# Splitting the last layer-norm tiles onto the GpSimd engine and re-spacing the norm, weight-store and high/low steps around the adjacency phase

A Trainium2 kernel in raw Bass, reviewed for correctness before it was run.

## The reference

~~~python
import numpy as np
import jax
import jax.numpy as jnp
def _softmax(x, axis=-1):
    return jax.nn.softmax(x, axis=axis)
def _gelu(x):
    return jax.nn.gelu(x, approximate=True)
def _silu(x):
    return jax.nn.silu(x)
def _sigmoid(x):
    return jax.nn.sigmoid(x)
def _layernorm(x, axis=-1, eps=1e-05):
    m = jnp.mean(x, axis=axis, keepdims=True)
    v = jnp.var(x, axis=axis, keepdims=True)
    return (x - m) / jnp.sqrt(v + eps)
def _scatter_add(tgt, idx, src, axis=0):
    return tgt.at[idx].add(src)
def _segment_sum(src, seg, n):
    return jax.ops.segment_sum(src, seg, n)
kernel_name = 'mk_adj_ffn_d1_adj_r2_6eced2'
def setup_inputs(seed: int=0):
    np.random.seed(seed)
    _w = jnp.asarray
    def _rec_inputs():
        import jax
        import jax.numpy as jnp
        _gk = jax.random.key(seed)
        x = 7.22e-05 + 1 * jax.random.normal(jax.random.fold_in(_gk, 1), (2048, 512), jnp.float32)
        _a = jax.random.bernoulli(jax.random.fold_in(_gk, 2), 0.00390625, (2048, 2048))
        _a = jnp.logical_or(_a, jnp.swapaxes(_a, -1, -2))
        _a = jnp.logical_or(_a, jnp.eye(2048, dtype=bool))
        _af = _a.astype(jnp.float32)
        _d = jnp.maximum(_af.sum(-1), 1.0) ** (-0.5)
        _af = _af * _d[..., :, None] * _d[..., None, :]
        adj = _af
        return (x, adj)
    x, adj = _rec_inputs()
    def _L0_gnn_setup():
        import jax, jax.numpy as jnp
        import numpy as np
        N = 4096
        D = 512
        def adjacent_mat(adj):
            adj = adj + jnp.eye(adj.shape[0], dtype=adj.dtype)
            deg = jnp.sum(adj, axis=1)
            dinv = jnp.where(deg > 0, deg ** (-0.5), 0.0).astype(adj.dtype)
            return dinv[:, None] * adj * dinv[None, :]
        key = jax.random.key(seed)
        k1, k2 = jax.random.split(key)
        x = jax.random.normal(k1, (N, D), dtype=jnp.float32)
        Coefficient2 = 1e-08 * jnp.ones((N, N), dtype=jnp.float32)
        A = jax.random.uniform(k2, (N, N), dtype=jnp.float32)
        return {'x': x, 'Coefficient2': Coefficient2, 'A': A}
    _L0_gnn_all = _L0_gnn_setup()
    _L0_gnn_in = {k: v for k, v in _L0_gnn_all.items() if k in ()}
    del _L0_gnn_all
    def _L0_ffn_setup():
        import jax, jax.numpy as jnp
        import numpy as np
        D_MODEL = 512
        EXPERT_DIM = 1024
        N_EXPERTS = 8
        LN_EPS = 1e-05
        def _bit_quant(W):
            scale = jnp.clip(jnp.mean(jnp.abs(W), axis=-1, keepdims=True), 1e-05, None)
            w_q = jnp.clip(jnp.round(W / scale), -1.0, 1.0) * scale
            return W + jax.lax.stop_gradient(w_q - W)
        key = jax.random.key(seed)
        ks = jax.random.split(key, 7)
        x = jax.random.normal(ks[0], (4, 1024, D_MODEL), dtype=jnp.float32)
        shared_w1 = jax.random.normal(ks[1], (EXPERT_DIM, D_MODEL), dtype=jnp.float32) / np.sqrt(EXPERT_DIM)
        shared_w2 = jax.random.normal(ks[2], (D_MODEL, EXPERT_DIM), dtype=jnp.float32) / np.sqrt(D_MODEL)
        expert_w1 = jax.random.normal(ks[3], (N_EXPERTS, EXPERT_DIM, D_MODEL), dtype=jnp.float32) / np.sqrt(EXPERT_DIM)
        expert_w2 = jax.random.normal(ks[4], (N_EXPERTS, D_MODEL, EXPERT_DIM), dtype=jnp.float32) / np.sqrt(D_MODEL)
        router_w = 0.02 * jax.random.normal(ks[5], (N_EXPERTS, D_MODEL), dtype=jnp.float32)
        ln_gamma = jnp.ones((D_MODEL,), dtype=jnp.float32)
        ln_beta = jnp.zeros((D_MODEL,), dtype=jnp.float32)
        return {'x': x, 'shared_w1': shared_w1, 'shared_w2': shared_w2, 'expert_w1': expert_w1, 'expert_w2': expert_w2, 'router_w': router_w, 'ln_gamma': ln_gamma, 'ln_beta': ln_beta}
    _L0_ffn_all = _L0_ffn_setup()
    _L0_ffn_in = {k: v for k, v in _L0_ffn_all.items() if k in ('shared_w1', 'shared_w2', 'expert_w1', 'expert_w2', 'router_w', 'ln_gamma', 'ln_beta')}
    del _L0_ffn_all
    return {'x': x, 'adj': adj, 'L0_ffn_shared_w1': _L0_ffn_in['shared_w1'], 'L0_ffn_shared_w2': _L0_ffn_in['shared_w2'], 'L0_ffn_expert_w1': _L0_ffn_in['expert_w1'], 'L0_ffn_expert_w2': _L0_ffn_in['expert_w2'], 'L0_ffn_router_w': _L0_ffn_in['router_w'], 'L0_ffn_ln_gamma': _L0_ffn_in['ln_gamma'], 'L0_ffn_ln_beta': _L0_ffn_in['ln_beta']}
def reference(x, adj, L0_ffn_shared_w1, L0_ffn_shared_w2, L0_ffn_expert_w1, L0_ffn_expert_w2, L0_ffn_router_w, L0_ffn_ln_gamma, L0_ffn_ln_beta):
    import jax
    import jax.numpy as jnp
    def _L0_gnn_ref(x, Coefficient2, A):
        import jax, jax.numpy as jnp
        import numpy as np
        N = 4096
        D = 512
        def adjacent_mat(adj):
            adj = adj + jnp.eye(adj.shape[0], dtype=adj.dtype)
            deg = jnp.sum(adj, axis=1)
            dinv = jnp.where(deg > 0, deg ** (-0.5), 0.0).astype(adj.dtype)
            return dinv[:, None] * adj * dinv[None, :]
        A_c = jax.lax.stop_gradient(A)
        adj = adjacent_mat((A_c + A_c.T) * 0.5)
        y = Coefficient2 @ adj
        y = y @ x
        return y
    def _L0_ffn_ref(x, shared_w1, shared_w2, expert_w1, expert_w2, router_w, ln_gamma, ln_beta):
        import jax, jax.numpy as jnp
        import numpy as np
        D_MODEL = 512
        EXPERT_DIM = 1024
        N_EXPERTS = 8
        LN_EPS = 1e-05
        def _bit_quant(W):
            scale = jnp.clip(jnp.mean(jnp.abs(W), axis=-1, keepdims=True), 1e-05, None)
            w_q = jnp.clip(jnp.round(W / scale), -1.0, 1.0) * scale
            return W + jax.lax.stop_gradient(w_q - W)
        mu = jnp.mean(x, axis=-1, keepdims=True)
        var = jnp.mean(jnp.square(x - mu), axis=-1, keepdims=True)
        h = (x - mu) / jnp.sqrt(var + LN_EPS) * ln_gamma + ln_beta
        sw1, sw2 = (_bit_quant(shared_w1), _bit_quant(shared_w2))
        shared_out = jax.nn.silu(jnp.einsum('btd,fd->btf', h, sw1)) @ sw2.T
        probs = jax.nn.softmax(h @ router_w.T, axis=-1)
        top_prob = jnp.max(probs, axis=-1)
        top_idx = jnp.argmax(probs, axis=-1)
        ew1, ew2 = (_bit_quant(expert_w1), _bit_quant(expert_w2))
        h1 = jax.nn.silu(jnp.einsum('btd,efd->ebtf', h, ew1))
        eo = jnp.einsum('ebtf,edf->ebtd', h1, ew2)
        gate = jax.nn.one_hot(top_idx, N_EXPERTS, dtype=h.dtype) * top_prob[..., None]
        routed_out = jnp.einsum('ebtd,bte->btd', eo, gate)
        return shared_out + routed_out
    x = x + _L0_gnn_ref(_layernorm(x, axis=-1), adj, adj)
    x = x + _L0_ffn_ref(_layernorm(x, axis=-1)[None], L0_ffn_shared_w1, L0_ffn_shared_w2, L0_ffn_expert_w1, L0_ffn_expert_w2, L0_ffn_router_w, L0_ffn_ln_gamma, L0_ffn_ln_beta)[0]
    return x
_drawn_inputs = setup_inputs
def setup_inputs(seed=0):
    import zlib
    import numpy as np
    out = dict(_drawn_inputs(seed))
    spreads = {'L0_ffn_ln_gamma': (1.0, 0.2), 'L0_ffn_ln_beta': (0.0, 0.284)}
    factors = {}
    for name, (base, spread) in spreads.items():
        noise = np.random.default_rng([zlib.crc32(name.encode()), seed]).standard_normal(out[name].shape)
        drawn = base * np.exp(spread * noise) if base else spread * noise
        out[name] = jnp.asarray(drawn.astype(out[name].dtype))
    for name, factor in factors.items():
        out[name] = (out[name] * factor).astype(out[name].dtype)
    return out
~~~

## The kernel before

This version passed the check below.

Parts that the change does not touch are left out, as marked.

~~~python
from contextlib import ExitStack
import concourse.bass as bass
from concourse import mybir
ALU = mybir.AluOpType
ACT = mybir.ActivationFunctionType
F32 = mybir.dt.float32
F16 = mybir.dt.float16
BF16 = mybir.dt.bfloat16
I32 = mybir.dt.int32
AX_X = mybir.AxisListType.X
ds = bass.ds
P = 128
N = 2048
D = 512
F = 1024
E = 8
UNITS = E + 1
NT = N // P
DB = D // P
FB = F // P
EPS = 1e-5
QMIN = 1e-5
Z_GROUPS = [(0, 8, (0, 1, 2, 3, 4, 5, 6, 7)), (8, 4, (0, 1, 2, 3)), (12, 4, (0, 1, 4, 5))]
Y_GROUPS = [(0, 6), (6, 6), (12, 4)]
G0_COLS = Z_GROUPS[0][1] * P
REST = N - G0_COLS
UNROLL = 4
A_SCALE = 256.0
U_SCALE = 16.0
CHUNK = 1024
CHUNKS = UNITS * F * D // (P * CHUNK)
ROUNDS = 4
ROUND_STEPS = 2 * NT // ROUNDS
EARLY = 6
EARLY_W1 = 2
EARLY0 = CHUNKS - ROUNDS * EARLY
MACROS = 12
STEPS = len(Y_GROUPS) * NT // MACROS
IDLE = 8
MIXED = 4
ROUTED_TILES = N // P + E - 1
TILES = NT + ROUTED_TILES
BASE_W = D + 1
RING = 4
AHEAD = RING - 1
PAD = N
def build(nc, x, adj, adj_t, w1, w2, router_t, gamma, beta, out):
    with ExitStack() as ctx:
        def sb(name, shape, dt):
            return ctx.enter_context(nc.sbuf_tensor(name, shape, dt))
        def sem(name):
            return ctx.enter_context(nc.semaphore(name))
        x1_dram = nc.dram_tensor("x1_scratch", [N, D], F32, kind="Internal").ap()
        h_dram = nc.dram_tensor("h_scratch", [N + P, 2 * D], F16, kind="Internal").ap()
        base_dram = nc.dram_tensor("base_scratch", [N + P, BASE_W], F32, kind="Internal").ap()
        s2_dram = nc.dram_tensor("s2_scratch", [UNITS, D], F32, kind="Internal").ap()
# ... lines 57 to 60 left out
        HALF = REST // 2
# ... lines 62 to 78 left out
        HL = Y_GROUPS[0][1] * P
# ... lines 80 to 153 left out
        bank = [ctx.enter_context(nc.psum_tensor(f"bank{i}", [P, 512], F32)) for i in range(8)]
# ... lines 155 to 255 left out
        DEG = 3
        XOPS = 3 * UNROLL + 1
        LN_OPS = 3
        WOPS = 3
        EARLY_CHUNKS = ROUNDS * EARLY + 2 * EARLY_W1
        def slot_count(n, b):
            return (n - b) * 8
        def early_count(rnd):
            return EARLY if rnd < 2 else EARLY + EARLY_W1
        def early(rnd, s):
            if isinstance(rnd, int) and rnd < 2:
                return EARLY * rnd + s, 2, EARLY0 + EARLY * rnd + s
# ... lines 268 to 279 left out
        def _(sp):
            sp.dma_start(xhat[:, 0:UNROLL, :], x_t[:, 0:UNROLL, :]).then_inc(x_in[0], 16)
            def load_a(j, s, first):
                if not first:
                    sp.wait_ge(slo_ok, j - 3)
# ... lines 285 to 326 left out
            for rnd in range(ROUNDS):
                for s in range(early_count(rnd)):
                    load_early(rnd, s)
            def macro(g, m, first):
                c0, nc_ = Y_GROUPS[g][0] * P, Y_GROUPS[g][1] * P
                for s in range(STEPS):
# ... lines 333 to 345 left out
            for g in range(3):
                m0 = g * NT // STEPS
                macro(g, m0, g == 0)
                with sp.Fori(m0 + 1, m0 + NT // STEPS) as m:
                    macro(g, m, False)
            for b in range(2):
# ... lines 352 to 354 left out
            def load_shared(n, b):
                sp.wait_ge(h_stored[b], slot_count(n, b) + 16)
                sp.dma_start(hrow[:, b, :], h_dram[ds(n * P, P), :]).then_inc(hrow_in[b], 16)
            def load_base(n, b):
# ... lines 359 to 375 left out
            for n in range(2, AHEAD + 3):
                next_shared(n, n % 2)
            with sp.Fori(1, (NT - AHEAD - 1) // 2) as i:
                for b in range(2):
                    next_shared(2 * i + b + AHEAD + 1, b)
# ... lines 381 to 383 left out
            sp.wait_ge(unit_ok, 1)
            with sp.Fori(0, ROUTED_TILES // 2) as i:
                for b in range(2):
                    u = sp.value_load(unit[0:1, ds(NT + 2 * i + b, 1)], min_val=0, max_val=UNITS - 1)
# ... lines 388 to 391 left out
            sp.dma_start(s2bc[:, 0, :], s2_dram[ds(u, 1), :].to_broadcast([P, D])).then_inc(s2_in[0], 16)
        @block.gpsimd
        def _(pool):
            def pool_wait(s, value):
                pool.wait_ge(s, value)
                pool.sem_inc(pool_waits, 1)
            nc.gpsimd.memset(ident[:], 0.0).then_inc(const0, 1)
            nc.gpsimd.memset(ident2[:], 0.0).then_inc(const0, 1)
            nc.gpsimd.memset(ones[:], 1.0).then_inc(const0, 1)
            pool.wait_ge(const0, 3)
            nc.gpsimd.affine_select(out=ident[:], in_=ident[:], compare_op=ALU.not_equal, fill=1.0, base=0,
                                    pattern=[[-1, P]], channel_multiplier=1).then_inc(consts, 1)
            nc.gpsimd.affine_select(out=ident2[:], in_=ident2[:], compare_op=ALU.not_equal, fill=2.0 * A_SCALE,
                                    base=0, pattern=[[-1, P]], channel_multiplier=1).then_inc(consts, 1)
            nc.gpsimd.affine_select(out=tri[:], in_=ones[:], compare_op=ALU.is_gt, fill=0.0, base=0,
                                    pattern=[[1, P]], channel_multiplier=-1).then_inc(consts, 1)
            nc.gpsimd.memset(unit[:, 0:NT], 0).then_inc(consts, 1)
            nc.gpsimd.memset(power[:, :], -0.5).then_inc(consts, 1)
            pool.wait_ge(consts, 5)
            def x_root(batch):
                pool.wait_ge(xv_ok, batch + 1)
                nc.gpsimd.tensor_tensor(r4[:, 1, :], r4[:, 0, :], power[:, :], ALU.pow).then_inc(xr_ok, 1)
            def sum_rest(i, s):
                pool.wait_ge(a_loaded[s], 16 * i + 16)
                pool.wait_ge(t_loaded[s % 2], 32 * i + 16 * (s // 2) + 16)
                nc.gpsimd.tensor_tensor(a_in[:, s, G0_COLS:N], a_in[:, s, G0_COLS:N], t_in[:, s % 2, G0_COLS:N],
                                        ALU.add).then_inc(rest_ok, 1)
            def round_roots(i, last):
                for s in range(UNROLL):
                    if s < UNROLL - 1:
                        sum_rest(i, s + 1)
                    elif not last:
                        sum_rest(i + 1, 0)
                    pool.wait_ge(deg_ok, UNROLL * i + s + 1)
                    nc.gpsimd.tensor_tensor(dv[:, s % 2, 3:4], dv[:, s % 2, 2:3], power[:, 0:1],
                                            ALU.pow).then_inc(deg_root, 1)
                if not last:
                    x_root(i + 1)
            x_root(0)
            sum_rest(0, 0)
            with pool.Fori(0, NT // UNROLL - 1) as i:
                round_roots(i, False)
            round_roots(NT // UNROLL - 1, True)
            def norm_pair(t):
                for r in range(2):
                    pool.wait_ge(ln_var, t + r + 1)
                    nc.gpsimd.tensor_tensor(rb[:, :, 1], rb[:, :, 0], power[:, 0:2], ALU.pow).then_inc(ln_root, 1)
                for b in range(2):
                    pool.wait_ge(ln_normed, t + b + 1)
                    nc.gpsimd.tensor_tensor(xb[:, b, :], xb[:, b, :], gb[:, 0, :], ALU.mult).then_inc(h_seq, 1)
                    pool.wait_ge(h_seq, t + b + 1)
                    nc.gpsimd.tensor_tensor(xb[:, b, :], xb[:, b, :], gb[:, 1, :], ALU.add).then_inc(h_ok, 1)
                for b in range(2):
                    pool.wait_ge(hhi_ok, t + b + 1)
                    nc.gpsimd.tensor_tensor(hb[:, b, D:2 * D], xb[:, b, :], hb[:, b, 0:D],
                                            ALU.subtract).then_inc(hlo_ok, 1)
                for b in range(2):
                    pool_wait(hlo_ok, t + b + 1)
                    pool.dma_start(h_dram[ds((t + b) * P, P), :], hb[:, b, :]).then_inc(h_stored[b], 16)
            pool.wait_ge(small_in, 48)
            with pool.Fori(0, NT // 2) as i:
                norm_pair(2 * i)
            pool.wait_ge(hlo_ok, NT)
            nc.gpsimd.iota(lane_no, pattern=[[1, P]], base=0, channel_multiplier=0,
                           allow_small_or_imprecise_dtypes=True).then_inc(route_consts, 1)
            nc.gpsimd.iota(tile_no, pattern=[[1, ROUTED_TILES]], base=0, channel_multiplier=0,
                           allow_small_or_imprecise_dtypes=True).then_inc(route_consts, 1)
            nc.gpsimd.iota(tok_pad, pattern=[[P, NT]], base=-PAD, channel_multiplier=1,
                           allow_small_or_imprecise_dtypes=True).then_inc(route_consts, 1)
            for b in range(2):
                pool.wait_ge(h_stored[b], 16 * NT // 2)
            pool.wait_ge(x1_stored, 48)
            nc.gpsimd.memset(zero_row, 0.0).then_inc(zero_ok, 1)
            pool.wait_ge(zero_ok, 1)
            pool.dma_start(h_dram[N:N + P, :], zero_row[:, 0:D].bitcast(F16)).then_inc(pads_stored, 16)
            pool.dma_start(base_dram[N:N + P, :], zero_row).then_inc(pads_stored, 16)
            pool.wait_ge(pads_stored, 32)
            pool.wait_ge(lst_ok, 1)
            pool.wait_ge(tr2_ok, NT)
            def tokens(n, b, use):
                at_ = idx[:, 2 * use + b:2 * use + b + 1]
                nc.gpsimd.tensor_copy(at_, lst[:, ds(n - NT, 1)]).then_inc(idx_ok[use], 1)
                pool_wait(idx_ok[use], n - NT + 1)
                return bass.IndirectOffsetOnAxis(ap=at_, axis=0)
# ... lines 476 to 498 left out
            gather_h(NT + 2, 0)
            with pool.Fori(0, (ROUTED_TILES - 3) // 2) as i:
                for b in range(2):
                    turn(NT + 2 * i + b, b)
# ... lines 503 to 509 left out
        def _(act):
            def split_s(j, b, first):
                act.wait_ge(sum_ok, j + 1)
                if not (first and j < 2):
                    act.wait_ge(p1_step, j - 1)
                    act.wait_ge(deg_ok, j - 1)
# ... lines 516 to 521 left out
            for s in range(UNROLL):
                split_s(s, s, True)
            with act.Fori(1, NT // UNROLL) as i:
                for s in range(UNROLL):
                    split_s(UNROLL * i + s, s, False)
            def z_high(g):
                t0, count, banks = Z_GROUPS[g]
                act.wait_ge(z_acc, g + 1)
                for k in range(count):
                    nc.scalar.activation(z_hi[:, t0 + k, :], acc[banks[k]], ACT.Copy,
                                         scale=dinvz[:, t0 + k:t0 + k + 1]).then_inc(zhi_ok, 1)
            def sums(chunk, b, src, first=False):
                q, kind, c = chunk
                if not first:
                    act.wait_ge(tern_ok, q - 1)
                for a in range(2):
                    if not (isinstance(q, int) and q == 0 and a == 0):
                        act.wait_ge(abs_ok, 2 * q + a)
                    nc.scalar.activation(junk[:, :], src[:, a * D:(a + 1) * D], ACT.Abs,
                                         accum_out=asum[:, b, a:a + 1]).then_inc(abs_ok, 1)
            def store_w(chunk, b):
                q, kind, c = chunk
                act.wait_ge(tr_ok, q + 1)
                dst = w1t if kind == 1 else w2t
                nc.scalar.activation(dst[:, ds(c * CHUNK, CHUNK)], pst[b], ACT.Copy).then_inc(wt_ok, 1)
            act.wait_ge(dinvz_ok, 1)
            z_high(0)
            LAG = 3
            def early_round(rnd):
                for s in range(early_count(rnd)):
                    q = early(rnd, s)[0]
                    if q >= LAG:
                        store_w(early(rnd, s - LAG) if s >= LAG else early(rnd - 1, s - LAG + early_count(rnd - 1)),
                                (q - LAG) % 2)
                    act.wait_ge(early_loaded[q % 3], 16 * (q // 3) + 16)
                    sums(early(rnd, s), q % 2, raw_early[q % 3], q < 2)
            early_round(0)
            early_round(1)
            z_high(1)
            early_round(2)
            early_round(3)
            def high(g, J, b, first=False):
                nc_ = Y_GROUPS[g][1] * P
                act.wait_ge(at_loaded[b], 8 * (J - b) + 16)
                if not first:
                    act.wait_ge(p2_step, J - 1)
                nc.scalar.activation(hl[:, b, 0, 0:nc_], at[:, b, 0:nc_], ACT.Copy, scale=A_SCALE).then_inc(athi_ok, 1)
            def macro(g, m, first, norm_t=None, x1_from=None):
                for s in range(STEPS):
                    b = s % 2
                    if not (first and s < 2) and (s != 1 or x1_from is None):
                        high(g, STEPS * m + s, b)
                    past = g == 2 and not (isinstance(m, int) and m == IDLE)
                    mm = m - past
                    if s >= LAG:
                        if not (isinstance(m, int) and m == IDLE):
                            store_w(later(g, mm, s - LAG), (s - LAG) % 2)
                    elif first:
                        store_w(early(ROUNDS - 1, s - LAG + early_count(ROUNDS - 1)), (s - LAG) % 2)
                    elif not (isinstance(m, int) and m == IDLE + 1):
                        store_w(later(g, mm - 1, s - LAG + STEPS), (s - LAG) % 2)
                    if not (isinstance(m, int) and m == IDLE):
                        act.wait_ge(raw_loaded[b], 32 * mm + 16 * (s // 2) + 16)
                        sums(later(g, mm, s), b, raw[:, b, :])
                    if s == 0 and norm_t is not None:
                        for e in range(2):
                            h_high(norm_t + e, e)
                    if s == 0 and x1_from is not None:
                        high(g, STEPS * m + 1, 1)
                        store_x1(g - 1, x1_from)
            def h_high(t, b):
                act.wait_ge(h_ok, t + 1)
                if not (isinstance(t, int) and t < 2):
                    act.wait_ge(h_stored[b], slot_count(t, b))
                nc.scalar.activation(hb[:, b, 0:D], xb[:, b, :], ACT.Copy).then_inc(hhi_ok, 1)
            def store_x1(g, xg):
                t0, count = Y_GROUPS[g]
                act.wait_ge(x1_ok, t0 + count)
                act.dma_start(x1_t[:, t0:t0 + count, :], xg).then_inc(x1_stored, 16)
            for b in range(2):
                high(0, b, b, True)
            z_high(2)
            macro(0, 0, True)
            with act.Fori(1, 4) as m:
                macro(0, m, False)
            macro(1, 4, False, x1_from=xg_r[:, 0:6, :])
            act.wait_ge(x1_stored, 16)
            macro(1, 5, False)
            with act.Fori(6, 8) as m:
                macro(1, m, False, 2 * m - 12)
            macro(2, 8, False, 4, x1_from=xg_r[:, 6:12, :])
            act.wait_ge(x1_stored, 32)
            macro(2, 9, False, 6)
            with act.Fori(10, MACROS) as m:
                macro(2, m, False, 2 * m - 12)
            for s in range(STEPS - LAG, STEPS):
                store_w(later(2, MACROS - 2, s), s % 2)
            store_x1(2, xg_z)
            def columns(n, r, used):
                act.wait_ge(tr2_ok, n + 1)
                if used is not None:
                    act.wait_ge(m1_ok, used)
                nc.scalar.activation(ht[r], ps_ht, ACT.Copy).then_inc(ht_ok, 1)
            def tile(n, b, lead):
                for half in range(2):
                    act.wait_ge(pre_ok, 2 * n + half + 1)
                    if lead >= 1:
                        act.wait_ge(h1lo_ok, 2 * n + half - 1)
                    cols = slice(half * 512, half * 512 + 512)
                    nc.scalar.activation(h1[:, cols], pre[:, cols], ACT.Silu).then_inc(h1_ok, 1)
                    if lead >= 2:
                        act.wait_ge(m2_ok, n - 1)
                    act.wait_ge(h1_ok, 2 * n + half + 1)
                    nc.scalar.activation(h1hl[:, b, 0, cols], h1[:, cols], ACT.Copy, scale=U_SCALE).then_inc(h1hi_ok, 1)
            def shared_store(n, b):
                act.wait_ge(y_ok, n + 1)
                act.dma_start(base_dram[ds(n * P, P), 0:D], base_t[:, b, 0:D]).then_inc(y_stored[b], 16)
            def shared_tile(n, r, cols=(), high=None):
                for c in cols[:1]:
                    columns(*c)
                tile(n, r % 2, min(n, 2) if isinstance(n, int) else 2)
                if high is not None:
                    for b in range(2):
                        h_high(high + b, b)
                if not (isinstance(n, int) and n == 0):
                    shared_store(n - 1, (r + 1) % 2)
                for c in cols[1:]:
                    columns(*c)
            columns(0, 0, None)
            shared_tile(0, 0, [(1, 1, None)])
            shared_tile(1, 1, [(2, 2, None), (3, 3, None)], 12)
            shared_tile(2, 2, [(4, 0, 1), (5, 1, 2)])
            shared_tile(3, 3, [(6, 2, 3)])
            for b in range(2):
                h_high(14 + b, b)
            with act.Fori(1, NT // RING - 1) as i:
                for r in range(RING):
                    n = RING * i + r
                    shared_tile(n, r, [(n + AHEAD, (r + AHEAD) % RING, n + AHEAD - RING + 1)])
            shared_tile(NT - 4, 0, [(NT - 1, 3, NT - 4)])
            shared_tile(NT - 3, 1)
            act.wait_ge(l_ok, NT + 1)
            nc.scalar.activation(ex[:, :, :], lg[:, :, :], ACT.Exp).then_inc(e_ok, 1)
            shared_tile(NT - 2, 2)
            shared_tile(NT - 1, 3)
            columns(NT, 0, NT - 1)
            act.wait_ge(gate_ok, 1)
            act.dma_start(base_dram[0:N, D:D + 1].rearrange("(t p) a -> p (t a)", p=P), gate,
                          allow_slow_non_contiguous=True).then_inc(gate_stored, 16)
            shared_store(NT - 1, 1)
            with act.Fori(NT // 2, TILES // 2) as i:
                for b in range(2):
                    columns(2 * i + b + 1, 1 - b, 2 * i + b)
# ... lines 675 to 677 left out
        def _(dve):
# ... lines 679 to 704 left out
            def finish(i, s):
# ... lines 706 to 728 left out
                nc.vector.scalar_tensor_tensor(out=u_lo[:, ds(j * D, D)], in0=xj, scalar=dinv[:, ds(j, 1)],
                                               in1=u_hi[:, ds(j * D, D)], op0=ALU.mult,
                                               op1=ALU.subtract).then_inc(u_ok, 1)
            def stream_round(i, first, last):
                for s in range(UNROLL):
                    if first and s == 0:
                        finish(i, s)
                    if s < UNROLL - 1:
                        sum_s(i, s + 1)
                    elif not last:
                        sum_s(i + 1, 0)
                    if not (first and s == 0):
                        finish(i, s)
                    if not last:
# ... lines 743 to 757 left out
            def z_low(g):
                t0, count, banks = Z_GROUPS[g]
                dve.wait_ge(z_acc, g + 1)
                for k in range(count):
                    dve.wait_ge(zhi_ok, t0 + k + 1)
                    nc.vector.scalar_tensor_tensor(out=z_lo[:, t0 + k, :], in0=acc[banks[k]],
                                                   scalar=dinvz[:, t0 + k:t0 + k + 1], in1=z_hi[:, t0 + k, :],
                                                   op0=ALU.mult, op1=ALU.subtract).then_inc(zlo_ok, 1)
            def ternary(chunk, b, src, first=False):
                q, kind, c = chunk
                base, n = WOPS * q, 0
                dve.wait_ge(abs_ok, 2 * q + 2)
                if kind == 1:
                    k, width, scale, total = 2, D, s1[:, ds(2 * c, 2)], asum[:, b, 0:2]
                else:
                    k, width, scale, total = 1, F, s2[:, ds(c, 1)], thr[:, b, 0, 1:2]
                    nc.vector.tensor_scalar(total, asum[:, b, 0:1], asum[:, b, 1:2], None, ALU.add).then_inc(w_seq, 1)
# ... lines 775 to 781 left out
                dve.wait_ge(w_seq, base + n)
                if not first:
                    dve.wait_ge(tr_ok, q - 1)
                for a in range(k):
                    cols = slice(a * width, (a + 1) * width)
                    nc.vector.tensor_scalar(tern[:, b, cols], src[:, cols], thr[:, b, 1, a:a + 1], None,
                                            ALU.is_lt).then_inc(w_seq, 1)
                for a in range(k):
                    n += 1
                    dve.wait_ge(w_seq, base + n)
                    cols = slice(a * width, (a + 1) * width)
                    ins = nc.vector.scalar_tensor_tensor(out=tern[:, b, cols], in0=src[:, cols],
                                                         scalar=thr[:, b, 0, a:a + 1], in1=tern[:, b, cols],
                                                         op0=ALU.is_gt, op1=ALU.subtract)
                assert n == WOPS
                ins.then_inc(tern_ok, 1)
            def early_round(rnd):
                for s in range(early_count(rnd)):
                    q = early(rnd, s)[0]
                    ternary(early(rnd, s), q % 2, raw_early[q % 3], q < 2)
            z_low(0)
            early_round(0)
# ... lines 804 to 806 left out
            early_round(3)
            def norm_parts(part, t):
                if isinstance(t, int) and t >= 12:
                    x1 = [xg_z[:, t - 12 + b, :] for b in range(2)]
                else:
                    x1 = [xg_r[:, ds(t + b, 1), :].rearrange("p a d -> p (a d)") for b in range(2)]
                n = 5 * t + (4 if part == 1 else 0)
                src = x1
                if part == 0:
                    dve.wait_ge(x1_ok, t + 2)
                if part:
                    src = [xb[:, b, :] for b in range(2)]
                    dve.wait_ge(ln_root, t + part)
                    for b in range(2):
                        nc.vector.tensor_scalar(src[b], x1[b] if part == 1 else src[b], mvb[:, b, 0:1], rb[:, b, 1:2],
                                                ALU.subtract, ALU.mult).then_inc(ln_seq if part == 1 else ln_normed, 1)
                if part == 2:
                    return
                for b in range(2):
                    if part == 1:
                        dve.wait_ge(ln_seq, n + 1 + b)
                    nc.vector.bn_stats(stb[:, b, :], src[b]).then_inc(ln_seq, 1)
                n += 2 if part == 1 else 0
                for b in range(2):
                    dve.wait_ge(ln_seq, n + 1 + b)
                    dve.sem_inc(dve_waits, 1)
                    nc.vector.bn_aggr(mvb[:, b, :], stb[:, b, :]).then_inc(ln_seq, 1)
                dve.wait_ge(ln_seq, n + 4)
                nc.vector.tensor_scalar(rb[:, :, 0], mvb[:, :, 1], EPS, None, ALU.add).then_inc(ln_var, 1)
            def low(g, J, b):
                nc_ = Y_GROUPS[g][1] * P
                dve.wait_ge(athi_ok, J + 1)
                nc.vector.scalar_tensor_tensor(out=hl[:, b, 1, 0:nc_], in0=at[:, b, 0:nc_], scalar=A_SCALE,
                                               in1=hl[:, b, 0, 0:nc_], op0=ALU.mult, op1=ALU.subtract).then_inc(atlo_ok, 1)
            def macro(g, m, norm_t=None, x1_from=None):
                for s in range(STEPS):
                    b = s % 2
                    if not (isinstance(m, int) and m == 0 and s < 2) and (s != 1 or x1_from is None):
                        low(g, STEPS * m + s, b)
                    if s == 0 and x1_from is not None:
                        x1_of_group(g - 1, x1_from)
                        low(g, STEPS * m + 1, 1)
                    if not (isinstance(m, int) and m == IDLE):
                        ternary(later(g, m - (g == 2), s), b, raw[:, b, :])
                    if norm_t is not None and s < 3:
                        norm_parts(s, norm_t)
            def x1_of_group(g, xg):
                t0, count = Y_GROUPS[g]
                x_rows = xg if g < 2 else raw[:, :, :].rearrange("p b (t d) -> p (b t) d", d=D)
                if g < 2:
                    dve.wait_ge(xg_in, 16 * Y_GROUPS[2][0] // 3)
                dve.wait_ge(p2_step, NT * (g + 1))
                for k in range(count):
                    if g == 2 and k % 2 == 0:
                        dve.wait_ge(xz_in[k // 2], 16)
                    nc.vector.scalar_tensor_tensor(out=xg[:, k, :], in0=acc[k], scalar=1.0 / (A_SCALE * U_SCALE),
                                                   in1=x_rows[:, k, :], op0=ALU.mult, op1=ALU.add).then_inc(x1_ok, 1)
            for b in range(2):
                low(0, b, b)
            z_low(2)
            macro(0, 0)
            with dve.Fori(1, 4) as m:
                macro(0, m)
            macro(1, 4, x1_from=xg_r[:, 0:6, :])
            with dve.Fori(5, 8) as m:
                macro(1, m, 2 * m - 10)
            macro(2, 8, 6, x1_from=xg_r[:, 6:12, :])
            with dve.Fori(9, MACROS - 1) as m:
                macro(2, m, 2 * m - 10)
            macro(2, MACROS - 1)
            x1_of_group(2, xg_z)
            r_n = [0]
            def rstep(ins):
                r_n[0] += 1
                chained(ins, r_seq, r_n[0])
            dve.wait_ge(small_in, 48)
            rstep(nc.vector.tensor_copy(r3[:, :, 0, :], rt[:, :, :]))
            rstep(nc.vector.tensor_tensor(rtr[:, :, :], rt[:, :, :], r3[:, :, 0, :], ALU.subtract))
            rstep(nc.vector.tensor_copy(r3[:, :, 1, :], rtr[:, :, :]))
            rstep(nc.vector.tensor_tensor(rtr[:, :, :], rtr[:, :, :], r3[:, :, 1, :], ALU.subtract))
            nc.vector.tensor_copy(r3[:, :, 2, :], rtr[:, :, :]).then_inc(r3_ok, 1)
            LO = 4
            def tile(n, b, shared, lead, u, between=()):
# ... lines 890 to 900 left out
                for half in range(2):
                    dve.wait_ge(h1hi_ok, 2 * n + half + 1)
                    cols = slice(half * 512, half * 512 + 512)
                    nc.vector.scalar_tensor_tensor(out=h1hl[:, b, 1, cols], in0=h1[:, cols], scalar=U_SCALE,
                                                   in1=h1hl[:, b, 0, cols], op0=ALU.mult,
                                                   op1=ALU.subtract).then_inc(h1lo_ok, 1)
            def route(n):
                k = [0]
                def step(ins):
# ... lines 910 to 919 left out
            def output(n, b, shared, lead):
                dve.wait_ge(m2_ok, n + 1)
                dve.wait_ge(s2_in[b], slot_count(n, b) + 16)
                if shared:
                    dve.wait_ge(base_in[b], slot_count(n, b) + 16)
                else:
                    dve.wait_ge(base_got[b], slot_count(n - NT, b) + 16)
                    if lead >= 2:
                        dve.wait_ge(out_stored[b], slot_count(n - NT, b))
                chained(nc.vector.scalar_tensor_tensor(out=s2bc[:, b, :], in0=ps_y[b][:, :], scalar=1.0 / U_SCALE,
                                                       in1=s2bc[:, b, :], op0=ALU.mult, op1=ALU.mult), y_seq, n + 1)
                if shared:
                    nc.vector.tensor_tensor(base_t[:, b, 0:D], base_t[:, b, 0:D], s2bc[:, b, :],
                                            ALU.add).then_inc(y_ok, 1)
                else:
                    nc.vector.scalar_tensor_tensor(out=o_t[:, b, :], in0=s2bc[:, b, :], scalar=base_t[:, b, D:D + 1],
                                                   in1=base_t[:, b, 0:D], op0=ALU.mult, op1=ALU.add).then_inc(y_ok, 1)
            def shared_tile(n, r, routes=(), between=()):
                lead = min(n, 2) if isinstance(n, int) else 2
                tile(n, r % 2, True, lead, 0, between)
                if not (isinstance(n, int) and n == 0):
                    output(n - 1, (r + 1) % 2, True, lead)
                for t in routes:
                    route(t)
            norm_parts(0, 12)
            norm_parts(1, 12)
            shared_tile(0, 0, [], [(norm_parts, 2, 12), (norm_parts, 0, 14)])
            shared_tile(1, 1, [1], [(route, 0)])
            shared_tile(2, 2, [3], [(route, 2)])
            shared_tile(3, 3, [5, 6], [(route, 4), (norm_parts, 1, 14)])
            norm_parts(2, 14)
            with dve.Fori(1, NT // RING - 1) as i:
                for r in range(RING):
                    n = RING * i + r
                    shared_tile(n, r, [n + AHEAD])
            shared_tile(NT - 4, 0, [NT - 1])
            q = [0]
            def rs_(ins):
                q[0] += 1
                chained(ins, rt_seq, q[0])
            dve.wait_ge(l_ok, NT)
            rs_(nc.vector.memset(rank[:, :, 0:1], 0.0))
            for e in range(1, E):
                rs_(nc.vector.tensor_tensor(rank[:, :, e:e + 1], rank[:, :, e - 1:e], hot[:, :, e - 1:e], ALU.max))
            rs_(nc.vector.tensor_tensor(seen[:, :, :], hot[:, :, :], rank[:, :, :], ALU.is_gt))
            rs_(nc.vector.memset(hot16[:, NT:NT + 1, :], 0.0))
            nc.vector.tensor_copy(hot16[:, 0:NT, :], seen[:, :, :]).then_inc(hot_ok, 1)
            nc.vector.tensor_tensor(lg[:, :, :], lg[:, :, :],
                                    mx.rearrange("p (t a) -> p t a", a=1).to_broadcast([P, NT, E]),
                                    ALU.subtract).then_inc(l_ok, 1)
            shared_tile(NT - 3, 1)
            dve.wait_ge(cnt_ok, 1)
            rs_(nc.vector.tensor_scalar(til[:, 0, :], ps_cnt[:, NT, :], float(P - 1), None, ALU.add))
# ... lines 973 to 992 left out
            nc.vector.tensor_tensor(tile_tok, tile_tok,
                                    tok_pad.rearrange("p (t a) -> p t a", a=1).to_broadcast([P, NT, ROUTED_TILES]),
                                    ALU.mult).then_inc(slots_ok, 1)
            shared_tile(NT - 2, 2)
            dve.wait_ge(list_ok, 1)
            nc.vector.tensor_scalar(lst, ps_list, float(PAD), None, ALU.add).then_inc(lst_ok, 1)
            shared_tile(NT - 1, 3)
            dve.wait_ge(e_ok, 1)
            rs_(nc.vector.tensor_reduce(se, ex[:, :, :], AX_X, ALU.add))
# ... lines 1002 to 1015 left out
            output(NT + 1, 1, False, 1)
            with dve.Fori(NT // 2 + 1, TILES // 2 - 1) as i:
                tile(2 * i + 1, 1, False, 2, load_unit(2 * i + 1))
                output(2 * i, 0, False, 2)
# ... lines 1020 to 1027 left out
        def _(pe):
# ... lines 1029 to 1040 left out
            def add_identity(g, u, start, tiles=None, left=()):
# ... lines 1042 to 1048 left out
                return last
            def turn_w(chunk, b, first):
                q, kind, c = chunk
                pe.wait_ge(tern_ok, q + 1)
# ... lines 1053 to 1066 left out
            add_identity(0, u_lo, False, (Z_GROUPS[0][1] - 1,)).then_inc(z_acc, 1)
            def early_round(g, rnd, first):
                t0, count, banks = Z_GROUPS[g]
                for k8 in range(ROUND_STEPS):
# ... lines 1071 to 1090 left out
            add_identity(2, u_lo, False).then_inc(z_acc, 1)
            def macro(g, m, first):
                t0, count = Y_GROUPS[g]
                for s in range(STEPS):
# ... lines 1095 to 1107 left out
                    for k in range(count):
                        if first and s == 0 and g == 0 and k in Z_GROUPS[2][2]:
                            pe.wait_ge(zlo_ok, 13 + Z_GROUPS[2][2].index(k))
                        if first and s == 0 and g:
                            pe.wait_ge(x1_ok, Y_GROUPS[g - 1][0] + k + 1)
                        c = slice(k * P, (k + 1) * P)
                        last = parts(acc[k], hl[:, b, 0, c], hl[:, b, 1, c], zj_hi, zj_lo, first and s == 0)
# ... lines 1115 to 1125 left out
            def rows_to_columns(n, b, shared):
                if shared:
                    pe.wait_ge(hrow_in[b], slot_count(n, b) + 16)
                else:
                    pe.wait_ge(hrow_got[b], slot_count(n - NT, b) + 16)
                if not (isinstance(n, int) and n == 0):
                    pe.wait_ge(ht_ok, n)
# ... lines 1133 to 1239 left out
def kernel(x, adj, L0_ffn_shared_w1, L0_ffn_shared_w2, L0_ffn_expert_w1, L0_ffn_expert_w2, L0_ffn_router_w,
# ... lines 1241 to 1255 left out
    args = [nc.dram_tensor(f"in_{k}", v.shape, mybir.dt.from_np(v.dtype), kind="ExternalInput").ap()
            for k, v in arrays.items()]
    out = nc.dram_tensor("out", (N, D), F32, kind="ExternalOutput").ap()
# ... lines 1259 to 1262 left out
~~~

## The change

The change shortens the hand-over from the adjacency product to the feed-forward phase. GpSimd now makes the fp16 high half of h for tiles 12 to 15 itself (`norm_pair(12, True)`, `norm_pair(14, True)`), so ScalarE no longer interrupts its shared tiles for `h_high`. In the third column group the norm parts move to steps 0, 2 and 3, with ScalarE's `h_high` one step later. At the start of the second product, one weight store moves ahead of the first `high`, and `z_high(2)`/`z_low(2)` run before the second `high`/`low`, so PE can start sooner.

~~~diff
--- before.py
+++ after.py
@@ -431,9 +431,9 @@
             sum_rest(0, 0)
             with pool.Fori(0, NT // UNROLL - 1) as i:
                 round_roots(i, False)
             round_roots(NT // UNROLL - 1, True)
-            def norm_pair(t):
+            def norm_pair(t, alone=False):
                 for r in range(2):
                     pool.wait_ge(ln_var, t + r + 1)
                     nc.gpsimd.tensor_tensor(rb[:, :, 1], rb[:, :, 0], power[:, 0:2], ALU.pow).then_inc(ln_root, 1)
                 for b in range(2):
@@ -441,17 +441,23 @@
                     nc.gpsimd.tensor_tensor(xb[:, b, :], xb[:, b, :], gb[:, 0, :], ALU.mult).then_inc(h_seq, 1)
                     pool.wait_ge(h_seq, t + b + 1)
                     nc.gpsimd.tensor_tensor(xb[:, b, :], xb[:, b, :], gb[:, 1, :], ALU.add).then_inc(h_ok, 1)
                 for b in range(2):
+                    if alone:
+                        pool.wait_ge(h_ok, t + b + 1)
+                        pool.wait_ge(h_stored[b], slot_count(t, b))
+                        nc.gpsimd.tensor_copy(hb[:, b, 0:D], xb[:, b, :]).then_inc(hhi_ok, 1)
                     pool.wait_ge(hhi_ok, t + b + 1)
                     nc.gpsimd.tensor_tensor(hb[:, b, D:2 * D], xb[:, b, :], hb[:, b, 0:D],
                                             ALU.subtract).then_inc(hlo_ok, 1)
                 for b in range(2):
                     pool_wait(hlo_ok, t + b + 1)
                     pool.dma_start(h_dram[ds((t + b) * P, P), :], hb[:, b, :]).then_inc(h_stored[b], 16)
             pool.wait_ge(small_in, 48)
-            with pool.Fori(0, NT // 2) as i:
+            with pool.Fori(0, Y_GROUPS[2][0] // 2) as i:
                 norm_pair(2 * i)
+            norm_pair(12, True)
+            norm_pair(14, True)
             pool.wait_ge(hlo_ok, NT)
             nc.gpsimd.iota(lane_no, pattern=[[1, P]], base=0, channel_multiplier=0,
                            allow_small_or_imprecise_dtypes=True).then_inc(route_consts, 1)
             nc.gpsimd.iota(tile_no, pattern=[[1, ROUTED_TILES]], base=0, channel_multiplier=0,
@@ -566,8 +572,9 @@
                 if not first:
                     act.wait_ge(p2_step, J - 1)
                 nc.scalar.activation(hl[:, b, 0, 0:nc_], at[:, b, 0:nc_], ACT.Copy, scale=A_SCALE).then_inc(athi_ok, 1)
             def macro(g, m, first, norm_t=None, x1_from=None):
+                high_step = 0 if g < 2 or x1_from is not None else 1
                 for s in range(STEPS):
                     b = s % 2
                     if not (first and s < 2) and (s != 1 or x1_from is None):
                         high(g, STEPS * m + s, b)
@@ -575,16 +582,16 @@
                     mm = m - past
                     if s >= LAG:
                         if not (isinstance(m, int) and m == IDLE):
                             store_w(later(g, mm, s - LAG), (s - LAG) % 2)
-                    elif first:
+                    elif first and s:
                         store_w(early(ROUNDS - 1, s - LAG + early_count(ROUNDS - 1)), (s - LAG) % 2)
-                    elif not (isinstance(m, int) and m == IDLE + 1):
+                    elif not (first or isinstance(m, int) and m == IDLE + 1):
                         store_w(later(g, mm - 1, s - LAG + STEPS), (s - LAG) % 2)
                     if not (isinstance(m, int) and m == IDLE):
                         act.wait_ge(raw_loaded[b], 32 * mm + 16 * (s // 2) + 16)
                         sums(later(g, mm, s), b, raw[:, b, :])
-                    if s == 0 and norm_t is not None:
+                    if norm_t is not None and s == high_step:
                         for e in range(2):
                             h_high(norm_t + e, e)
                     if s == 0 and x1_from is not None:
                         high(g, STEPS * m + 1, 1)
@@ -597,11 +604,12 @@
             def store_x1(g, xg):
                 t0, count = Y_GROUPS[g]
                 act.wait_ge(x1_ok, t0 + count)
                 act.dma_start(x1_t[:, t0:t0 + count, :], xg).then_inc(x1_stored, 16)
-            for b in range(2):
-                high(0, b, b, True)
+            store_w(early(ROUNDS - 1, early_count(ROUNDS - 1) - LAG), (EARLY_CHUNKS - LAG) % 2)
+            high(0, 0, 0, True)
             z_high(2)
+            high(0, 1, 1, True)
             macro(0, 0, True)
             with act.Fori(1, 4) as m:
                 macro(0, m, False)
             macro(1, 4, False, x1_from=xg_r[:, 0:6, :])
@@ -635,26 +643,21 @@
                     nc.scalar.activation(h1hl[:, b, 0, cols], h1[:, cols], ACT.Copy, scale=U_SCALE).then_inc(h1hi_ok, 1)
             def shared_store(n, b):
                 act.wait_ge(y_ok, n + 1)
                 act.dma_start(base_dram[ds(n * P, P), 0:D], base_t[:, b, 0:D]).then_inc(y_stored[b], 16)
-            def shared_tile(n, r, cols=(), high=None):
+            def shared_tile(n, r, cols=()):
                 for c in cols[:1]:
                     columns(*c)
                 tile(n, r % 2, min(n, 2) if isinstance(n, int) else 2)
-                if high is not None:
-                    for b in range(2):
-                        h_high(high + b, b)
                 if not (isinstance(n, int) and n == 0):
                     shared_store(n - 1, (r + 1) % 2)
                 for c in cols[1:]:
                     columns(*c)
             columns(0, 0, None)
             shared_tile(0, 0, [(1, 1, None)])
-            shared_tile(1, 1, [(2, 2, None), (3, 3, None)], 12)
+            shared_tile(1, 1, [(2, 2, None), (3, 3, None)])
             shared_tile(2, 2, [(4, 0, 1), (5, 1, 2)])
             shared_tile(3, 3, [(6, 2, 3)])
-            for b in range(2):
-                h_high(14 + b, b)
             with act.Fori(1, NT // RING - 1) as i:
                 for r in range(RING):
                     n = RING * i + r
                     shared_tile(n, r, [(n + AHEAD, (r + AHEAD) % RING, n + AHEAD - RING + 1)])
@@ -837,8 +840,9 @@
                 nc_ = Y_GROUPS[g][1] * P
                 dve.wait_ge(athi_ok, J + 1)
                 nc.vector.scalar_tensor_tensor(out=hl[:, b, 1, 0:nc_], in0=at[:, b, 0:nc_], scalar=A_SCALE,
                                                in1=hl[:, b, 0, 0:nc_], op0=ALU.mult, op1=ALU.subtract).then_inc(atlo_ok, 1)
+            NORM_STEPS = {0: (), 1: (0, 1, 2), 2: (0, 2, 3)}
             def macro(g, m, norm_t=None, x1_from=None):
                 for s in range(STEPS):
                     b = s % 2
                     if not (isinstance(m, int) and m == 0 and s < 2) and (s != 1 or x1_from is None):
@@ -847,10 +851,10 @@
                         x1_of_group(g - 1, x1_from)
                         low(g, STEPS * m + 1, 1)
                     if not (isinstance(m, int) and m == IDLE):
                         ternary(later(g, m - (g == 2), s), b, raw[:, b, :])
-                    if norm_t is not None and s < 3:
-                        norm_parts(s, norm_t)
+                    if norm_t is not None and s in NORM_STEPS[g]:
+                        norm_parts(NORM_STEPS[g].index(s), norm_t)
             def x1_of_group(g, xg):
                 t0, count = Y_GROUPS[g]
                 x_rows = xg if g < 2 else raw[:, :, :].rearrange("p b (t d) -> p (b t) d", d=D)
                 if g < 2:
@@ -860,11 +864,11 @@
                     if g == 2 and k % 2 == 0:
                         dve.wait_ge(xz_in[k // 2], 16)
                     nc.vector.scalar_tensor_tensor(out=xg[:, k, :], in0=acc[k], scalar=1.0 / (A_SCALE * U_SCALE),
                                                    in1=x_rows[:, k, :], op0=ALU.mult, op1=ALU.add).then_inc(x1_ok, 1)
-            for b in range(2):
-                low(0, b, b)
+            low(0, 0, 0)
             z_low(2)
+            low(0, 1, 1)
             macro(0, 0)
             with dve.Fori(1, 4) as m:
                 macro(0, m)
             macro(1, 4, x1_from=xg_r[:, 0:6, :])
@@ -945,10 +949,10 @@
             norm_parts(1, 12)
             shared_tile(0, 0, [], [(norm_parts, 2, 12), (norm_parts, 0, 14)])
             shared_tile(1, 1, [1], [(route, 0)])
             shared_tile(2, 2, [3], [(route, 2)])
-            shared_tile(3, 3, [5, 6], [(route, 4), (norm_parts, 1, 14)])
-            norm_parts(2, 14)
+            norm_parts(1, 14)
+            shared_tile(3, 3, [5, 6], [(route, 4), (norm_parts, 2, 14)])
             with dve.Fori(1, NT // RING - 1) as i:
                 for r in range(RING):
                     n = RING * i + r
                     shared_tile(n, r, [n + AHEAD])
~~~

## The check

The check is the build for the chip, then a run in the instruction-level simulator with its race detector on. The run must end, and the outputs must be finite and agree with the reference within bounds. The ways it can end:

A. it passes
B. a data race: two accesses to the same memory (SBUF, PSUM or DRAM) that nothing orders, a PSUM bank conflict among them
C. a semaphore race: a wait that different increments can meet, or an increment or clear that is not ordered with a wait and can change what the wait sees
D. deadlock or hang: instructions wait on each other for ever, whether the build finds the cycle, the simulator stops, or the run times out
E. NaN or inf turns up in an output or on the way
F. wrong values: finite, but they differ from the reference by more than the check allows
G. a read of memory that was never written or still holds another tile's data, or an access out of bounds
H. the build refuses the kernel: no space, an operand or instruction that the hardware rules do not allow, or a check of the builder such as low-precision accumulation
I. the chip stops the program with an error

## The review, before the run

**Early weight stores.** `early_round` on ScalarE stores chunks up to q = 24, leaving 25, 26 and 27. The new call stores `early(3, 5)`, q = 25, from buffer (28-3)%2 = 1. In `macro(0, 0, True)`, s = 0 now matches neither `elif first and s` nor `elif not (first or ...)`. Steps 1 and 2 store 26 and 27 from buffers 0 and 1, so nothing is stored twice or skipped.

The moved call waits for `tr_ok` 26. DVE's `ternary` for q = 27 already waits `tr_ok, q - 1` = 26 before `low(0, 0)`. PE must therefore reach that turn without any `low` result, and the earlier store cannot close a cycle.

**z_high/z_low against the second high/low.** `athi_ok` still counts J = 0, then J = 1, and DVE uses the same order. `z_high(2)` needs only `z_acc` 3. PE's overwrite of banks 0, 1, 4 and 5 still waits for `zlo_ok` 13 to 16. Safe.

**Norm spacing in group 2.** DVE runs t = 6, 8, 10 in m = 8, 9, 10 at steps 0, 2, 3. ScalarE runs `h_high` for them in m = 9, 10, 11 at step 1.
- At m = 9 step 1, ScalarE waits for `h_ok` 7, which needs DVE's part 2 at m = 8 step 3. The `high` for J = 35 that DVE needs there was issued in m = 8.
- DVE's part 1 for t = 8 at m = 9 step 2 waits for `ln_root` 9, hence for `norm_pair(6)` and `hhi_ok` 8. ScalarE gives that at m = 9 step 1, after `high` J = 37 and that step's sums. There is no cycle.
- m = 8 keeps `high_step` 0 because `x1_from` is set, and t = 4 finished on DVE in m = 7.

**Counts.** The pool loop covers t = 0 to 10, then 12 and 14. `hhi_ok` gets 12 increments from ScalarE and 4 from GpSimd. GpSimd has already waited for 12, so its own increments are ordered behind. `hlo_ok` and `h_stored` still reach 16 and 128. `ln_seq` bases (5t, +4) are unchanged.

**xb.** The new `tensor_copy` waits for `h_ok`, and the subtract waits for `hhi_ok`. DVE overwrites xb for t = 14 only after `ln_root` 15, which GpSimd issues after waiting for `hlo_ok` 14. Safe.

**Tiles 14 and 15.** `norm_parts(1, 14)` before `shared_tile(3, ...)` needs `ln_root` 15. That follows `norm_pair(12, True)`, which no longer needs ScalarE. Part 2 in the tile's `between` needs `ln_root` 16, from GpSimd's second root. Progress holds.

**Lost ordering.** `hlo_ok` 16 no longer implies that ScalarE is past shared tile 3. Buffers active in that tile are also active in later tiles, so the routing constants should not overlay them. The allocation is not shown.

**Least trusted place.** `pool.wait_ge(h_stored[b], slot_count(t, b))` passes the pair base t, while `h_high` receives t + e. For b = 1 the thresholds are (12-1)*8 = 88 and (14-1)*8 = 104, where 96 and 112 were meant.

This wait protects `hb[:, 1, :]` from being rewritten while the store of tile 11 or 13 still reads it. The Trainium skill's DMA page says the engines post their semaphore increments separately and only the full 16 means completion. On silicon, 88 could pass halfway through that store.

If a DMA adds 16 in one step, the values are 80 then 96. Only the sixth store can then meet 88, and only the seventh can meet 104. Each store is issued after the previous one on its slot has been waited for, so no other increment competes. The wait then acts as 96 or 112 and orders the buffer. A simulator or detector that splits the increments would report a race here.

**Numerics.** The fp32 to fp16 copy and the residual are the same split as before, with the copy on another engine.

Chances: A 0.70, B 0.13, C 0.07, D 0.04, E 0.01, F 0.02, G 0.01, H 0.02, I 0.00.

Forecast: A

## The result

The version failed with a semaphore race.

~~~text
SemaphoreRace: Pool (I-881) waits for semaphore $156 h_stored1 >= 88, which can be met part-way through Pool (I-859) (incremented it to 96): on hardware the wait may pass before all of it has landed.
~~~

## The repair

A later version passed the same check. Against the failing version:

~~~diff
--- before.py
+++ after.py
@@ -438,19 +438,19 @@
                     nc.gpsimd.tensor_tensor(rb[:, :, 1], rb[:, :, 0], power[:, 0:2], ALU.pow).then_inc(ln_root, 1)
                 for b in range(2):
                     pool.wait_ge(ln_normed, t + b + 1)
                     nc.gpsimd.tensor_tensor(xb[:, b, :], xb[:, b, :], gb[:, 0, :], ALU.mult).then_inc(h_seq, 1)
                     pool.wait_ge(h_seq, t + b + 1)
                     nc.gpsimd.tensor_tensor(xb[:, b, :], xb[:, b, :], gb[:, 1, :], ALU.add).then_inc(h_ok, 1)
                 for b in range(2):
                     if alone:
                         pool.wait_ge(h_ok, t + b + 1)
-                        pool.wait_ge(h_stored[b], slot_count(t, b))
+                        pool.wait_ge(h_stored[b], slot_count(t + b, b))
                         nc.gpsimd.tensor_copy(hb[:, b, 0:D], xb[:, b, :]).then_inc(hhi_ok, 1)
                     pool.wait_ge(hhi_ok, t + b + 1)
                     nc.gpsimd.tensor_tensor(hb[:, b, D:2 * D], xb[:, b, :], hb[:, b, 0:D],
                                             ALU.subtract).then_inc(hlo_ok, 1)
                 for b in range(2):
                     pool_wait(hlo_ok, t + b + 1)
                     pool.dma_start(h_dram[ds((t + b) * P, P), :], hb[:, b, :]).then_inc(h_stored[b], 16)
             pool.wait_ge(small_in, 48)
             with pool.Fori(0, Y_GROUPS[2][0] // 2) as i:
~~~

## Why

The fault is the threshold in the line added to `norm_pair`:

`pool.wait_ge(h_stored[b], slot_count(t, b))`

`slot_count(n, b)` returns `(n - b) * 8` and expects the tile's own number. Tiles alternate between the two slots of `hb`, and each store adds 16 to `h_stored[b]`. For tile n with n - b even, the earlier stores on its slot number (n - b)/2, so the full count is 8(n - b), always a multiple of 16. Inside `norm_pair`, `t` is the number of the pair, and the tile in slot b is `t + b`.

For b = 0 the two agree: 96 for tile 12 and 112 for tile 14. For b = 1 they differ.

- `norm_pair(12, True)` prepares tile 13. Its slot was used by tiles 1, 3, 5, 7, 9 and 11, six stores, so 96 is needed. The line asks for (12 - 1) * 8 = 88.
- `norm_pair(14, True)` prepares tile 15 and needs 112. The line asks for (14 - 1) * 8 = 104.

The message follows from the first case. The pool loop has `Y_GROUPS[2][0] // 2` = 6 trips. Its last trip, t = 10, stores tile 11 and raises `h_stored[1]` from 80 to 96. That is the increment "incremented it to 96" attributed to I-859. The wait for 88, I-881, is the one in `norm_pair(12, True)` with b = 1, the only Pool wait shown that computes 88. The value 88 lies between 80 and 96, so it can be met while that store is only half complete.

The wait guards the next line, `nc.gpsimd.tensor_copy(hb[:, b, 0:D], xb[:, b, :])`, which overwrites the bytes that the store of tile 11 reads. Before the change ScalarE made this half for all tiles. Its calls passed the tile number, as in `h_high(norm_t + e, e)` and `h_high(high + b, b)`, so `slot_count(t, b)` inside `h_high` was correct there. The same expression became wrong in a function whose `t` names a pair.

The repair changes one argument: `slot_count(t + b, b)`. The b = 1 thresholds become 96 and 112, the full totals of the stores of tiles 11 and 13; b = 0 is unchanged. This is a cure and does not merely quiet the check: the copy now waits until the whole earlier store has completed. No other wait in the GpSimd code shown between the store of tile 11 and the copy for tile 13 requires `h_stored[1]` to reach 96; the wait for 96 at b = 0 is on `h_stored[0]`.

The repair leaves everything else alone and passes. The moved weight store, the order of `high`, `z_high`, `low` and `z_low`, `high_step`, `NORM_STEPS`, and the new places of `norm_parts(1, 14)` and `norm_parts(2, 14)` therefore have nothing to do with the failure.

The message names only the wait for 88. By the same arithmetic 104 falls inside the store that ends at 112, but no run above shows a report for it. Nor does the evidence show whether the failing version would have produced wrong numbers in the simulator.

## On a chip

The fault can do harm on a chip: the Trainium skill's DMA page says that a store issued from GpSimd posts one +1 from each of 16 engines as it finishes, and that an intermediate value does not tell which bytes have landed. At 88 up to eight engines may still be reading `hb[:, 1, :]`, so high halves of tile 13 could be stored as rows of tile 11 in `h_dram`, with no error raised. How often the timing would allow this is shown by nothing above; the norm work between the store and the wait may make the window small.

## The review in hindsight

The review named the cause and chose another letter. It singled out the exact line, computed 88 and 104 against 96 and 112, and cited the separate increments of the DMA engines, yet forecast A and gave C only 0.07.

The step that went wrong is resting the forecast on "If a DMA adds 16 in one step, the values are 80 then 96", followed by "The wait then acts as 96 or 112 and orders the buffer." Under that condition the arithmetic holds, and the review added that a detector that splits the increments would report a race. The forecast nevertheless took the condition as the likely case, against the skill page the review had just cited. The check runs with a race detector, and letter C covers a wait that different increments can meet. A threshold of 88 on a semaphore fed only by increments of 16 fits it without any timing argument.

The supporting claim, "Each store is issued after the previous one on its slot has been waited for", rests on the same condition at tile 13. There the wait in question is that very wait, and with separate increments 88 does not cover all of the store of tile 11. Tile 13's store could then be issued while tile 11's is unfinished, and 104 could be met by a mixture of increments from both.

The rest of the tracing agrees with the repair, which left the reordered steps unchanged and passed.

## What to carry to other kernels

When a guarded write moves to another engine or helper, re-evaluate its wait threshold with real numbers for every slot, and check whether the helper's index means a tile or the first tile of a pair. On a semaphore fed only by DMA increments of 16, a threshold that is meant to show a finished transfer and is not a multiple of 16 is a fault in itself, because it can be met part-way through a transfer. Slot 0 can be right by accident, so work out slot 1 as well.
